# A change to a kernel

A Trainium2 kernel in raw Bass. Each change is traced through the code before it is run; then its result is given, and at the end why.

## The inputs

The reference program's inputs, by name, type and shape:

~~~text
x: float32 [8, 100, 512]
ctx_1024: float32 [8, 722, 512]
L0_xattn_Wq: float32 [512, 512]
L0_xattn_bq: float32 [512]
L0_xattn_Wk: float32 [512, 512]
L0_xattn_bk: float32 [512]
L0_xattn_Wv: float32 [512, 512]
L0_xattn_bv: float32 [512]
L0_xattn_Wo: float32 [512, 512]
L0_xattn_bo: float32 [512]
L0_ffn_theta: float32 [512, 512]
L0_ffn_phi: float32 [512, 512]
L0_ffn_theta_noise: float32 [512, 512]
L0_ffn_phi_noise: float32 [512, 512]
~~~

## The kernel

This version passes the check below. Parts that the changes do not touch are left out, as marked.

~~~python
from contextlib import ExitStack
import concourse.bass as bass
from concourse import mybir
F32 = mybir.dt.float32
BF16 = mybir.dt.bfloat16
F16 = mybir.dt.float16
I32 = mybir.dt.int32
ALU = mybir.AluOpType
ACT = mybir.ActivationFunctionType
AX = mybir.AxisListType.X
AXY = mybir.AxisListType.XY
P = 128
CK = 121
KC = 6
TWO_PI = 6.283185307179586
TWO_PI_HI = 6.28125
TWO_PI_LO = TWO_PI - TWO_PI_HI
ROUND = 1.5 * 2.0 ** 23
PI_BELOW = 3.1415925
W_SCALE = 64.0
# ... lines 21 to 28 stand in the diff
def weave(a, w, every, lead=0):
    for _ in range(lead):
        next(w, None)
    for _ in a:
        for _ in range(every):
            next(w, None)
    for _ in w:
        pass
def build_kernel(nc, x, ctx_in, Wq, bq, Wk, bk, Wv, bv, Wo, bo, theta, phi, theta_noise, phi_noise, out):
    B, L, D = x.shape
    N = 722
    H = 16
    DH = D // H
    DC = D // P
    G = H // DC
    HH = H // 2
    NH = 2 * B
    NP = CK * KC
    HALF = N // 2
    SCALE = float(DH) ** -0.5
    NCAND = 8 * PIECES
    cuts = [N * i // PIECES for i in range(PIECES + 1)]
    assert D == DC * P and tuple(ctx_in.shape[2:]) == (KC, DC, CK)
    PHASES = range(-1, NH + 2)
    two, one, k_use = {}, {}, {}
    for i in PHASES:
# ... lines 55 to 57 left out
        if odd:
            if b < 0:
                use(one, ("xT", 0))
            if b + 1 < B:
                for half in range(2):
                    for m in range(2):
                        use(one, ("k", b + 1, m, half))
                        use(k_use, (b + 1, m, half))
                if b >= 0:
                    use(one, ("xT", b + 1))
# ... lines 68 to 70 left out
            if 0 <= b - 1 < B:
                use(one, ("x2T", b - 1))
                use(one, ("ffn", b - 1, 0))
                use(one, ("ffn", b - 1, 1))
        else:
            if b < B:
                for m in (2, 3):
                    for half in range(2):
                        use(one, ("k", b, m, half))
                        use(k_use, (b, m, half))
# ... lines 81 to 87 left out
        if 0 <= i - 1 < NH:
            use(two, ("tau", i - 1))
# ... lines 90 to 92 left out
        for h in range(G, HH):
# ... lines 94 to 96 left out
    with es:
        def sb(name, shape, dt=F32):
            return es.enter_context(nc.sbuf_tensor(name, shape, dt))
        def sem(name):
            return es.enter_context(nc.semaphore(name))
        wq, wo = sb("wq", [P, DC, D]), sb("wo", [P, DC, D])
        wk2, wv2 = sb("wk2", [P, 2, DC, D], F16), sb("wv2", [P, 2, DC, D], F16)
        wcos, wsin = sb("wcos", [P, DC, D]), sb("wsin", [P, DC, D])
        ctx_f = sb("ctx_f", [P, 3, DC, CK])
        ctx2 = sb("ctx2", [P, 2, DC, NP], F16)
        k_f = sb("k_f", [P, 2, HALF])
        ks = sb("ks", [P, 2, 2, N], F16)
        kst = sb("kst", [P, 3, HH, NP], F16)
        qn = sb("qn", [L, H, 3 * DH], F16)
        qst = sb("qst", [P, 2, H, L], F16)
        tt = sb("tt", [L, HH, 3], F16)
        t_rest = sb("t_rest", [L, 2, HH])
        v = sb("v", [P, 3, KC, D // 2])
# ... lines 115 to 121 stand in the diff
        bk_c, bv_c = sb("bk_c", [P, DC]), sb("bv_c", [P, DC])
        bq2 = sb("bq2", [1, 2, D], F16)
        one16 = sb("one16", [1, L], F16)
        bo_b = sb("bo_b", [L, D])
        xq, xr, x1, att = (sb(n, [L, D]) for n in ("xq", "xr", "x1", "att"))
        sq = sb("sq", [L, 2, D])
        q_f, x2n = sq[:, 0, :], sq[:, 1, :]
# ... lines 129 to 137 stand in the diff
        again_m = sb("again_m", [P, 1])
        again_i = sb("again_i", [P, 1], I32)
        count, inv_count, new_sum, delta = (sb(n, [L, 1]) for n in ("count", "inv_count", "new_sum", "delta"))
# ... lines 141 to 146 stand in the diff
        wv_f = s_flat[:, HH * N:HH * N + DC * D].rearrange("p (c n) -> p c n", c=DC)
        v_flat = v[:, :, :, :].rearrange("p a k n -> p (a k n)")
        noise_c = v_flat[:, 0:DC * D].rearrange("p (c n) -> p c n", c=DC)
        ctx_first = s_flat[:, DC * D:DC * D + 3 * DC * CK].rearrange("p (k c n) -> p k c n", k=3, c=DC)
        noise_s = s_flat[:, HH * N + DC * D:HH * N + 2 * DC * D].rearrange("p (c n) -> p c n", c=DC)
        bq_r = att[0:1, :]
        turns = pT[:, :, :, :].rearrange("p a c n -> p (a c n)")[:, 0:DC * D].rearrange("p (c n) -> p c n", c=DC)
        ring2 = es.enter_context(nc.psum_tensor("ring2", [P, 2, 2, 512], F32))
        ring1 = es.enter_context(nc.psum_tensor("ring1", [P, 3, 512], F32))
        mix_bank = es.enter_context(nc.psum_tensor("mix_bank", [P, 512], F32))
        mix_ps, flag_ps = mix_bank[:, 0:L], mix_bank[0:1, P:P + HH]
        in_xq, in_xr, in_bias, in_bo = (sem(n) for n in ("in_xq", "in_xr", "in_bias", "in_bo"))
        in_ctx = [sem(f"in_ctx{n}") for n in range(3)]
        in_first = [sem(f"in_first{n}") for n in range(3)]
        kst_in = [sem(f"kst_in{n}") for n in range(2)]
        in_wk, in_wq, in_wv, in_wo = (sem(n) for n in ("in_wk", "in_wq", "in_wv", "in_wo"))
        in_angle = [sem("in_theta"), sem("in_phi")]
        stored = sem("stored")
        pool_const, dve_const, bq_ready, four_ready = (sem(n) for n in ("pool_const", "dve_const", "bq_ready", "four_ready"))
        split_ready, weight_step, angle_step, angle_ready, ffn_w = (
            sem(n) for n in ("split_ready", "weight_step", "angle_step", "angle_ready", "ffn_w"))
        two_full, two_read, one_full, one_read = (sem(n) for n in ("two_full", "two_read", "one_full", "one_read"))
# ... lines 169 to 176 stand in the diff
        res_ready, x1_ready, sqsum_ready, root_ready, y_ready = (
            sem(n) for n in ("res_ready", "x1_ready", "sqsum_ready", "root_ready", "y_ready"))
        def seen1(key):
            return one[key] + 1
        def seen2(key):
            return two[key] + 1
        def st_unit(i, g, c):
            return (KC // 2) * (2 * i + g) + c
        block = es.enter_context(nc.Block())
        @block.sync
        def _(sp):
            def weight(dst, src, done):
                sp.dma_start(dst, src.rearrange("(c p) n -> p c n", p=P)).then_inc(done, 16)
# ... lines 190 to 197 left out
            def load_xq(b):
                if b > 0:
                    sp.wait_ge(one_read, seen1(("xT", b - 1)))
# ... lines 201 to 205 left out
            def stack_k(b, m):
                half = 2 * b + m // 2
                n = DC * b + m
                if half >= 3:
                    sp.wait_ge(two_full, two["st", half - 3, 1, KC // 2 - 1] + 1)
                sp.wait_ge(one_read, seen1(("k", b, m, 1)))
                for j in range(G):
                    rows, head = slice(DH * j, DH * (j + 1)), G * (m % 2) + j
                    for at in (0, 2 * DH):
                        sp.dma_start(kst[at:at + DH, half % 3, head, 0:N], ks[rows, n % 2, 0, :]).then_inc(kst_in[n % 2], 16)
                sp.wait_ge(k_lo_ready, k_use[b, m, 1] + 1)
                for j in range(G):
                    rows, head = slice(DH * j, DH * (j + 1)), G * (m % 2) + j
                    sp.dma_start(kst[DH:2 * DH, half % 3, head, 0:N], ks[rows, n % 2, 1, :]).then_inc(kst_in[n % 2], 16)
# ... lines 220 to 226 left out
            for dst, src in ((bk_c, bk), (bv_c, bv)):
                sp.dma_start(dst[:, :], src.rearrange("(m p) -> p m", p=P),
# ... lines 229 to 238 left out
            sp.dma_start(bo_b[:, :], bo.rearrange("(a n) -> a n", a=1).broadcast_to([L, D])).then_inc(in_bo, 16)
# ... lines 240 to 269 left out
        def _(pool):
            pool.memset(ident[:, :], 0.0).then_inc(pool_const, 1)
            pool.wait_ge(pool_const, 1)
            pool.affine_select(out=ident[:, :], in_=ident[:, :], compare_op=ALU.not_equal, fill=1.0,
                               base=0, pattern=[[-1, P]], channel_multiplier=1).then_inc(pool_const, 1)
            pool.wait_ge(pool_const, 2)
            pool.tensor_scalar(ident16[:, :], ident[:, 0:L], 1.0, None, ALU.mult).then_inc(pool_const, 1)
            pool.wait_ge(pool_const, 3)
            pool.memset(ones[:, :], 1.0).then_inc(pool_const, 1)
# ... lines 279 to 281 left out
            pool.memset(kst[0:96, :, :, N:NP], 0.0).then_inc(pool_const, 1)
            pool.wait_ge(pool_const, 6)
            def fours(n):
                pool.memset(kst[96:99, n, :, :], T_SCALE).then_inc(four_ready, 1)
                pool.wait_ge(four_ready, n + 1)
            def low_ctx(b, kc):
# ... lines 288 to 290 left out
                pool.tensor_tensor(ctx2[:, 1, :, at], ctx_f[:, n % 3, :, :], ctx2[:, 0, :, at],
                                   ALU.subtract).then_inc(ctx_lo_ready, 1)
                pool.wait_ge(ctx_lo_ready, n + 1)
            def low_k(b, m, half):
                n, u = DC * b + m, k_use[b, m, half]
                at = slice(HALF * half, HALF * (half + 1))
                pool.wait_ge(one_read, seen1(("k", b, m, half)))
                pool.tensor_tensor(ks[:, n % 2, 1, at], k_f[:, u % 2, :], ks[:, n % 2, 0, at],
                                   ALU.subtract).then_inc(k_lo_ready, 1)
                pool.wait_ge(k_lo_ready, u + 1)
            def low_q(b):
                pool.wait_ge(one_read, seen1(("q", b)))
                pool.tensor_tensor(qn[:, :, 2 * DH:3 * DH], q_f.rearrange("p (h d) -> p h d", h=H),
                                   qn[:, :, 0:DH], ALU.subtract).then_inc(q_lo_ready, 1)
                pool.wait_ge(q_lo_ready, b + 1)
            def residual(b):
# ... lines 307 to 309 left out
                pool.tensor_tensor(xr[:, :], xr[:, :], bo_b[:, :], ALU.add).then_inc(res_ready, 1)
                pool.wait_ge(res_ready, b + 1)
            def attended_x(b):
# ... lines 313 to 315 left out
                pool.tensor_tensor(x1[:, :], att[:, :], xr[:, :], ALU.add).then_inc(x1_ready, 1)
                pool.wait_ge(x1_ready, b + 1)
            def sum_squares(b):
                pool.wait_ge(one_read, seen1(("ffn", b, 1)))
                pool.tensor_tensor(sq[:, 1, :], sq[:, 0, :], sq[:, 1, :], ALU.add).then_inc(sqsum_ready, 1)
                pool.wait_ge(sqsum_ready, b + 1)
            def y_of(b):
                pool.wait_ge(root_ready, b + 1)
                pool.tensor_tensor(att[:, :], x1[:, :], sq[:, 0, :], ALU.add).then_inc(y_ready, 1)
                pool.wait_ge(y_ready, b + 1)
            def split_tau(i):
                n = 5 * i
# ... lines 328 to 334 stand in the diff
                pool.tensor_tensor(t_rest[:, 1, :], t_rest[:, 0, :], tt[:, :, 0], ALU.subtract).then_inc(tau_step, 1)
                pool.wait_ge(tau_step, n + 3)
                pool.tensor_scalar(tt[:, :, 1], t_rest[:, 1, :], 1.0, None, ALU.mult).then_inc(tau_step, 1)
                pool.wait_ge(tau_step, n + 4)
                pool.tensor_tensor(tt[:, :, 2], t_rest[:, 1, :], tt[:, :, 1], ALU.subtract).then_inc(tau_step, 1)
                pool.wait_ge(tau_step, n + 5)
                pool.sem_inc(tau_split, 1)
            pool.wait_ge(in_bias, 48)
            pool.tensor_scalar(bq_r, bq_r, W_SCALE, None, ALU.mult).then_inc(bq_ready, 1)
            pool.wait_ge(bq_ready, 1)
            pool.tensor_scalar(bq2[:, 0, :], bq_r, 1.0, None, ALU.mult).then_inc(bq_ready, 1)
            pool.wait_ge(bq_ready, 2)
            pool.tensor_tensor(bq2[:, 1, :], bq_r, bq2[:, 0, :], ALU.subtract).then_inc(bq_ready, 1)
            pool.wait_ge(bq_ready, 3)
            for i in PHASES:
                b, odd = divmod(i, 2)
                attended = 0 <= i - 1 < NH
                if odd:
# ... lines 353 to 355 left out
                    if attended:
# ... lines 357 to 365 left out
                else:
# ... lines 367 to 369 left out
                    if attended:
# ... lines 371 to 386 left out
        def _(pe):
# ... lines 388 to 397 left out
            def three_terms(psum, lhs, w, done):
                for c in range(DC):
                    for n, (i, j) in enumerate(((0, 0), (0, 1), (1, 0))):
                        last = nc.tensor.matmul(psum, lhs(c, i), w(c, j), start=(c == 0 and n == 0),
                                                stop=(c == DC - 1 and n == 2))
                    if c == DC - 1:
                        last.then_inc(done, 1)
                    yield
            def k_of(b, m, half):
                if m == 0 and b == 0 and half == 0:
                    pe.wait_ge(split_ready, 1)
                pe.wait_ge(ctx_lo_ready, KC * b + KC // 2 * (half + 1))
                psum = slot1(("k", b, m, half))[:, 0:HALF]
                yield from three_terms(psum, lambda c, i: wk2[:, i, c, m * P:(m + 1) * P],
                                       lambda c, j: ctx2[:, j, c, half * HALF:(half + 1) * HALF], one_full)
            def v_of(b, kc):
# ... lines 414 to 416 left out
                yield from three_terms(psum, lambda c, i: ctx2[:, i, c, kc * CK:(kc + 1) * CK],
                                       lambda c, j: wv2[:, j, c, :], one_full)
            def transpose_x(key, src):
                psum = slot1(key)
                for c in range(DC):
                    last = nc.tensor.transpose(psum[:, c * L:(c + 1) * L], src[:, c * P:(c + 1) * P], ident[0:L, 0:L])
                last.then_inc(one_full, 1)
            def xT_of(b):
                pe.wait_ge(xn_ready, b + 1)
                transpose_x(("xT", b), xq)
                yield
            def q_of(b):
# ... lines 429 to 431 left out
                pe.wait_ge(one_read, seen1(("xT", b)))
                psum = slot1(("q", b))[0:L, :]
                for c in range(DC):
                    nc.tensor.matmul(psum, xT[:, c, :], wq[:, c, :], start=(c == 0), stop=False)
                    yield
                nc.tensor.matmul(psum, one16[:, :], bq2[:, 0, :], start=False, stop=False)
                nc.tensor.matmul(psum, one16[:, :], bq2[:, 1, :], start=False, stop=True).then_inc(one_full, 1)
                yield
            def o_of(b):
                if b == 0:
                    pe.wait_ge(in_wo, 16)
                pe.wait_ge(aT_ready, DC * (b + 1))
                psum = slot1(("o", b))[0:L, :]
                for c in range(DC):
                    last = nc.tensor.matmul(psum, aT[:, c, :], wo[:, c, :], start=(c == 0), stop=(c == DC - 1))
                    if c == DC - 1:
                        last.then_inc(one_full, 1)
                    yield
            def ffn_of(b):
                pe.wait_ge(x2n_ready, b + 1)
                transpose_x(("x2T", b), x2n)
                yield
                if b == 0:
                    pe.wait_ge(ffn_w, 2)
                pe.wait_ge(one_read, seen1(("x2T", b)))
                for n, w in enumerate((wcos, wsin)):
                    psum = slot1(("ffn", b, n))[0:L, :]
                    for c in range(DC):
                        last = nc.tensor.matmul(psum, x2T[:, c, :], w[:, c, :], start=(c == 0), stop=(c == DC - 1))
                        if c == DC - 1:
                            last.then_inc(one_full, 1)
# ... lines 463 to 469 stand in the diff
                    if h % G == 0:
                        n = DC * b + 2 * part + h // G
                        pe.wait_ge(kst_in[n % 2], 16 * 3 * G * (n // 2 + 1))
                    if h == 0:
                        pe.wait_ge(two_read, seen2(("qT", b, part)))
                    psum = slot2(("s", i, h))
                    for half in range(2):
                        last = nc.tensor.matmul(psum[0:L, half, 0:HALF], qst[0:3 * DH, b % 2, HH * part + h, :],
                                                kst[0:3 * DH, i % 3, h, half * HALF:(half + 1) * HALF],
                                                start=True, stop=True)
                    last.then_inc(two_full, 1)
                    yield
            def transpose_q(b):
                pe.wait_ge(q_lo_ready, b + 1)
                for part in range(2):
                    psum = slot2(("qT", b, part))
                    for h in range(HH):
                        last = nc.tensor.matmul(psum[0:3 * DH, h // G, (h % G) * L:(h % G + 1) * L],
                                                qn[:, HH * part + h, :], ident16[0:L, :], start=True, stop=True)
                    last.then_inc(two_full, 1)
                    yield
            def mix(i, g, c2):
                if c2 == 0:
                    pe.wait_ge(aT_ready, 2 * i + g)
# ... lines 494 to 496 left out
                for c in range(2):
                    kc = 2 * c2 + c
                    for j in range(G):
                        last = nc.tensor.matmul(mix_ps[DH * j:DH * (j + 1), :],
# ... lines 501 to 503 left out
                last.then_inc(mix_done, 1)
            def attend(i):
                b, part = divmod(i, 2)
                pe.wait_ge(tau_split, i + 1)
                pe.wait_ge(verified, i + 1)
                if i < 3:
                    pe.wait_ge(four_ready, i + 1)
                psum = slot2(("tau", i))
                for h in range(HH):
                    last = nc.tensor.matmul(psum[96:99, h // G, (h % G) * L:(h % G + 1) * L], tt[:, h, :],
                                            ident16[0:L, :], start=True, stop=True)
                last.then_inc(two_full, 1)
                yield
                pe.wait_ge(two_read, seen2(("tau", i)))
                before = None
                for g in range(2):
                    for c2 in range(KC // 2):
                        psum = slot2(("st", i, g, c2))
                        for c in range(2):
                            kc = 2 * c2 + c
                            for j in range(G):
                                last = nc.tensor.matmul(psum[0:CK, c, j * L:(j + 1) * L],
                                                        kst[0:99, i % 3, G * g + j, kc * CK:(kc + 1) * CK],
                                                        qst[0:99, b % 2, HH * part + G * g + j, :],
                                                        start=True, stop=True)
                        last.then_inc(two_full, 1)
                        yield
                        if before:
                            mix(*before)
                            yield
                        before = (i, g, c2)
                mix(*before)
                yield
            def chain(*parts):
                for part in parts:
                    yield from part
            def run(steps, n):
                for _ in range(n):
                    next(steps, None)
            pe.wait_ge(pool_const, 6)
            for i in PHASES:
                b, odd = divmod(i, 2)
                attended, scored = 0 <= i - 1 < NH, i + 1 < NH
                early = scores(i + 1, range(G)) if scored else iter(())
                late = scores(i + 1, range(G, HH)) if scored else iter(())
                units = attend(i - 1) if attended else iter(())
                if odd:
# ... lines 551 to 559 stand in the diff
                    fill = ffn_of(b - 1) if 0 <= b - 1 < B else iter(())
                    run(fill, 5)
# ... lines 562 to 584 stand in the diff
                    if b > 0:
                        run(o_of(b - 1), 4)
        @block.scalar
        def _(act):
            def full1(key):
                act.wait_ge(one_full, one[key] + 1)
                return ring1[:, one[key] % 3, :]
            def full2(key):
# ... lines 593 to 596 left out
            def k_of(b, m, half):
                n, u = DC * b + m, k_use[b, m, half]
                src = full1(("k", b, m, half))[:, 0:HALF]
                at = slice(HALF * half, HALF * (half + 1))
                if n >= 2 and half == 0:
                    act.wait_ge(kst_in[n % 2], 16 * 3 * G * (n // 2))
                nc.scalar.activation(ks[:, n % 2, 0, at], src, ACT.Identity, bias=bk_c[:, m:m + 1],
                                     scale=1.0 / W_SCALE)
                if u >= 2:
                    act.wait_ge(k_lo_ready, u - 1)
                nc.scalar.activation(k_f[:, u % 2, :], src, ACT.Identity, bias=bk_c[:, m:m + 1],
                                     scale=1.0 / W_SCALE).then_inc(one_read, 1)
# ... lines 609 to 629 left out
            def xT_of(b):
                copy(xT[:, :, :], full1(("xT", b))[:, 0:DC * L].rearrange("p (m l) -> p m l", m=DC))\
# ... lines 632 to 642 left out
            def qT_of(b):
                for part in range(2):
# ... lines 645 to 647 left out
                    dst = qst[0:3 * DH, b % 2, HH * part:HH * (part + 1), :]
# ... lines 649 to 654 left out
            def ln_sd(b, mv, sd, stat, done):
                act.wait_ge(stat, b + 1)
                nc.scalar.activation(sd[:, 0:1], mv[:, 1:2], ACT.Sqrt, bias=eps_t[:, :]).then_inc(done, 1)
            def x2T_of(b):
                copy(x2T[:, :, :], full1(("x2T", b))[:, 0:DC * L].rearrange("p (m l) -> p m l", m=DC))\
# ... lines 660 to 670 left out
            def score(i, h):
                src = full2(("s", i, h))
                if h == 0 and i == 1:
                    act.wait_ge(angle_step, 7)
                if h == 0 and i >= 2:
                    act.wait_ge(verified, i - 1)
                copy(S[0:L, HH * (i % 2) + h, :].rearrange("p (a n) -> p a n", a=2),
                     src[0:L, :, 0:HALF]).then_inc(two_read, 1)
            def mixed(i, g):
# ... lines 680 to 696 stand in the diff
                dst = qst[96:99, b % 2, HH * part:HH * (part + 1), :]
                copy(dst.rearrange("p (a j) l -> p a (j l)", a=2), src).then_inc(two_read, 1)
                if i == 0:
                    act.wait_ge(angle_ready, 2)
                for g in range(2):
                    for c2 in range(KC // 2):
                        u = st_unit(i, g, c2)
                        src = full2(("st", i, g, c2))[0:CK, :, 0:G * L]
                        if u >= 3:
                            act.wait_ge(mix_done, u - 2)
                        nc.scalar.activation(pT[0:CK, u % 3, :, :], src, ACT.Relu).then_inc(two_read, 1)
# ... lines 708 to 710 left out
            def run(steps, n):
                for _ in range(n):
                    next(steps, None)
            for dst, src, done in ((wk_f, Wk, in_wk), (wq[:, :, :], Wq, in_wq)):
                act.dma_start(dst, src.rearrange("(c p) n -> p c n", p=P)).then_inc(done, 16)
            act.wait_ge(dve_const, 1)
            ln_sd(0, mv1, sd1, ln1_stat, ln1_sd)
            for kc in range(KC):
                high_ctx(0, kc)
            act.wait_ge(in_bias, 48)
# ... lines 721 to 727 stand in the diff
                    if b + 1 < B:
                        k_of(b + 1, 0, 0)
# ... lines 730 to 750 stand in the diff
                        square(b - 1, 0)
                    if scored:
                        for h in range(G):
                            score(i + 1, h)
                            if h == 2 and 0 <= b - 1 < B:
                                square(b - 1, 1)
                    elif 0 <= b - 1 < B:
                        square(b - 1, 1)
                    if attended:
                        attend(i - 1)
                    if scored:
                        for h in range(G, HH):
                            score(i + 1, h)
                else:
                    if b < B:
                        k_of(b, 2, 0)
# ... lines 767 to 785 stand in the diff
                        ln_sd(b + 1, mv1, sd1, ln1_stat, ln1_sd)
                    if i == 2:
                        for n, w in enumerate((wcos, wsin)):
                            act.wait_ge(angle_ready, n + 1)
                            nc.scalar.activation(w[:, :, :], w[:, :, :], ACT.Sin).then_inc(ffn_w, 1)
                    for h in range(G):
                        if scored:
                            score(i + 1, h)
                        if h == 2 and b < B:
                            v_of(b, 3)
                    if attended:
                        attend(i - 1)
                    for h in range(G, HH):
# ... lines 799 to 806 left out
        def _(dve):
            done = [0]
            def after(n):
                dve.wait_ge(step, n)
            def counted(ins):
                ins.then_inc(step, 1)
                done[0] += 1
                return done[0]
            def stats(b, src, st, mv, stat):
                n = counted(nc.vector.bn_stats(st[:, :], src[:, :]))
                after(n)
                nc.vector.bn_aggr(mv[:, :], st[:, :]).then_inc(stat, 1)
            def normalise(b, src, mv, sd, dst, sd_done, ready):
                dve.wait_ge(sd_done, b + 1)
                n = counted(nc.vector.reciprocal(sd[:, 1:2], sd[:, 0:1]))
                after(n)
                nc.vector.tensor_scalar(dst, src[:, :], mv[:, 0:1], sd[:, 1:2],
                                        ALU.subtract, ALU.mult).then_inc(ready, 1)
            def ln1_stats(b):
                dve.wait_ge(in_xq, 16 * (b + 1))
                stats(b, xq, st1, mv1, ln1_stat)
            def ln1_apply(b):
                normalise(b, xq, mv1, sd1, xq[:, :], ln1_sd, xn_ready)
            def maxes(i, h):
                dve.wait_ge(two_read, seen2(("s", i, h)))
                for n in range(PIECES):
# ... lines 833 to 854 stand in the diff
                    after(n_mask)
                    n_fold = counted(nc.vector.tensor_tensor(fold[:, :, 2:2 + E // 2], over[:, :, 0:E // 2],
                                                             over[:, :, E // 2:E], ALU.add))
                    after(n_dif)
                    counted(nc.vector.reduce_sum(f_sum[:, :], dif[:, :, 0:E], AX))
                    after(n_fold)
                    n_count = counted(nc.vector.reduce_sum(n_over[:, :], fold[:, :, 0:2 + E // 2], AX))
                    after(n_count)
                    n = counted(nc.vector.reciprocal(step_t[:, :], n_over[:, :]))
                    after(n)
# ... lines 865 to 874 stand in the diff
                dve.wait_ge(fix, n + 1)
                nc.vector.reciprocal(inv_count[:, :], count[:, :]).then_inc(fix, 1)
                dve.wait_ge(fix, n + 2)
                nc.vector.scalar_tensor_tensor(delta[:, :], total, -1.0, inv_count[:, :],
                                               ALU.add, ALU.mult).then_inc(fix, 1)
# ... lines 880 to 894 stand in the diff
                nc.vector.transpose(againT[:, :], again[:, :]).then_inc(fix, 1)
                dve.wait_ge(fix, n + 2)
                nc.vector.reduce_max(again_m[:, :], againT[:, :], AX).then_inc(fix, 1)
                dve.wait_ge(fix, n + 3)
                nc.vector.tensor_copy(again_i[:, :], again_m[:, :]).then_inc(fix, 1)
                dve.wait_ge(fix, n + 4)
                left = [dve.value_load(again_i[32 * q:32 * q + 1, 0:1], min_val=0, max_val=1) for q in range(P // 32)]
                with dve.If(left[0] + left[1] + left[2] + left[3] > 0):
                    with dve.Fori(0, NEWTON_MAX) as _:
                        dve.sem_clear(fix)
# ... lines 905 to 911 stand in the diff
                nc.vector.tensor_tensor(t_rest[:, 1, :], t_rest[:, 0, :], tt[:, :, 0], ALU.subtract).then_inc(fix, 1)
                dve.wait_ge(fix, 3)
                nc.vector.tensor_scalar(tt[:, :, 1], t_rest[:, 1, :], 1.0, None, ALU.mult).then_inc(fix, 1)
                dve.wait_ge(fix, 4)
                nc.vector.tensor_tensor(tt[:, :, 2], t_rest[:, 1, :], tt[:, :, 1], ALU.subtract).then_inc(fix, 1)
                dve.wait_ge(fix, 5)
            def settle(i):
                dve.sem_clear(check_step)
                dve.wait_ge(flag_sum, i + 1)
                nc.vector.scalar_tensor_tensor(flag_bits[:, :], flag_ps, 0.0, bit[:, :], ALU.is_gt, ALU.mult,
                                               accum_out=flag_code[:, :]).then_inc(check_step, 1)
                dve.wait_ge(check_step, 1)
                nc.vector.tensor_copy(flag_i[:, :], flag_code[:, :]).then_inc(check_step, 1)
                dve.wait_ge(check_step, 2)
                todo = dve.value_load(flag_i[0:1, 0:1], min_val=0, max_val=2 ** HH - 1)
                with dve.If(todo > 0):
                    dve.wait_ge(tau_split, i + 1)
                    for h in range(HH):
                        with dve.If((todo >> h) & 1 > 0):
                            refine(i, h)
                    split_again(i)
                dve.sem_inc(verified, 1)
# ... lines 934 to 940 left out
            def angles(i, w, noise, shift):
# ... lines 942 to 947 left out
                link(nc.vector.scalar_tensor_tensor(w[:, :, :], w[:, :, :], shift, noise, ALU.add, ALU.add))
                yield
                link(nc.vector.tensor_scalar(turns, w[:, :, :], 1.0 / TWO_PI, ROUND, ALU.mult, ALU.add))
                link(nc.vector.tensor_scalar(turns, turns, ROUND, None, ALU.subtract))
                link(nc.vector.scalar_tensor_tensor(w[:, :, :], turns, -TWO_PI_HI, w[:, :, :], ALU.mult, ALU.add))
                link(nc.vector.scalar_tensor_tensor(w[:, :, :], turns, -TWO_PI_LO, w[:, :, :], ALU.mult, ALU.add))
                link(nc.vector.tensor_scalar(w[:, :, :], w[:, :, :], PI_BELOW, -PI_BELOW, ALU.min, ALU.max))
                dve.sem_inc(angle_ready, 1)
                yield
            def low_ctx(kc):
                at = slice(CK * kc, CK * (kc + 1))
                src = ctx_f[:, kc, :, :] if kc < 3 else ctx_first[:, kc - 3, :, :]
                dve.wait_ge(ctx_hi_ready, kc + 1)
                nc.vector.tensor_tensor(ctx2[:, 1, :, at], src, ctx2[:, 0, :, at], ALU.subtract).then_inc(ctx_lo_ready, 1)
            def split_weight(n, w2, w_f, loaded):
                dve.wait_ge(loaded, 16)
                nc.vector.tensor_scalar(w2[:, 0, :, :], w_f, W_SCALE, None, ALU.mult).then_inc(weight_step, 1)
                dve.wait_ge(weight_step, n + 1)
# ... lines 966 to 972 stand in the diff
                 counted(nc.vector.memset(fold[:, :, 0:2], TINY))][-1]
            after(n)
            ln1_stats(0)
            ln1_apply(0)
            split_weight(0, wk2, wk_f, in_wk)
            for kc in range(KC):
                low_ctx(kc)
            cosine, sine = angles(0, wcos, noise_c, TWO_PI / 4), angles(1, wsin, noise_s, 0.0)
            next(cosine)
            next(cosine)
            next(sine)
            split_weight(1, wv2, wv_f, in_wv)
            for i in range(NH):
# ... lines 986 to 998 stand in the diff
                    next(sine)
            settle(NH - 1)
            ln2_stats(B - 1)
            ln2_apply(B - 1)
_INS = ["x", "ctx_1024", "L0_xattn_Wq", "L0_xattn_bq", "L0_xattn_Wk", "L0_xattn_bk", "L0_xattn_Wv", "L0_xattn_bv",
        "L0_xattn_Wo", "L0_xattn_bo", "L0_ffn_theta", "L0_ffn_phi", "L0_ffn_theta_noise", "L0_ffn_phi_noise"]
def kernel(**inputs):
    import numpy as np
# ... lines 1007 to 1010 left out
    for name in _INS:
        a = np.asarray(inputs[name])
        if name == "ctx_1024":
            a = np.pad(a, ((0, 0), (0, CK * KC - a.shape[1]), (0, 0)))
            a = a.reshape(a.shape[0], KC, CK, -1, P).transpose(0, 4, 1, 3, 2)
# ... lines 1016 to 1022 left out
~~~

## The check

Each version is built for the chip and then run in the instruction-level simulator with its race detector on. The run must end, and the outputs must be finite and agree with the reference within bounds. A version can fail by a data race, a semaphore race, a deadlock, NaN or inf, wrong values, a read of memory that it has not written, or a refusal by the build. The simulator fills memory that was never written with NaN and refuses most reads of bytes that still belong to an earlier tile.

## Change 1, to the kernel above

~~~diff
--- before.py
+++ after.py
@@ -21,8 +21,8 @@
 T_SCALE = 4.0
 LN_EPS = 1e-5
 SUM_TOL = 1e-5
-PIECES = 12
-RANKS = (3, 5, 8, 8)
+PIECES = 16
+RANKS = (2, 4, 6, 8)
 NEWTON_MAX = 28
 TINY = 2.0 ** -20
 SCRATCH = 2048
@@ -115,7 +115,7 @@
         S = sb("S", [P, H, N])
         pT = sb("pT", [P, 3, 2, G * L])
         aT = sb("aT", [P, DC, L])
-        xT, x2T = sb("xT", [P, DC, L]), sb("x2T", [P, DC, L])
+        xT = x2T = sb("xT", [P, DC, L])
         ident = sb("ident", [P, P])
         ident16 = sb("ident16", [P, L], F16)
         ones = sb("ones", [L, 1])
@@ -129,9 +129,9 @@
         cand = sb("cand", [L, HH, NCAND])
         dif, over = sb("dif", [L, HH, NCAND]), sb("over", [L, HH, NCAND], BF16)
         fold = sb("fold", [L, HH, 2 + NCAND // 2], BF16)
-        neg_tau = sb("neg_tau", [L, 2, HH])
-        f_sum, step_t, n_over, row_sum, excess = (sb(n, [L, HH]) for n in ("f_sum", "step_t", "n_over", "row_sum", "excess"))
-        zero, above = sb("zero", [L, 1]), sb("above", [L, 1])
+        tau = sb("tau", [L, 2, HH])
+        f_sum, step_t, n_over, n_now, n_edge = (sb(n, [L, HH]) for n in ("f_sum", "step_t", "n_over", "n_now", "n_edge"))
+        zero, minus = sb("zero", [L, 1]), sb("minus", [L, 1])
         bit, flag_bits = sb("bit", [1, HH]), sb("flag_bits", [1, HH])
         flag_code, flag_i = sb("flag_code", [1, 1]), sb("flag_i", [1, 1], I32)
         again, againT = sb("again", [P, 32]), sb("againT", [P, 32])
@@ -141,6 +141,7 @@
         eps_t = sb("eps_t", [L, 1])
         st1, mv1, sd1 = sb("st1", [L, 6]), sb("mv1", [L, 2]), sb("sd1", [L, 2])
         st2, mv2, sd2 = sb("st2", [L, 6]), sb("mv2", [L, 2]), sb("sd2", [L, 2])
+        relu_row = dif[:, :, :].rearrange("p g n -> p (g n)")[:, 0:N]
         mask_row = over[:, :, :].rearrange("p g n -> p (g n)")[:, 0:N]
         s_flat = S[:, :, :].rearrange("p h n -> p (h n)")
         wk_f = s_flat[:, 0:DC * D].rearrange("p (c n) -> p c n", c=DC)
@@ -169,8 +170,8 @@
         ctx_hi_ready, ctx_lo_ready, k_lo_ready, q_lo_ready = (
             sem(n) for n in ("ctx_hi_ready", "ctx_lo_ready", "k_lo_ready", "q_lo_ready"))
         mix_done, aT_ready = sem("mix_done"), sem("aT_ready")
-        tau_ready, relu_done, flag_ready, flag_sum, verified, tau_step, tau_split = (
-            sem(n) for n in ("tau_ready", "relu_done", "flag_ready", "flag_sum", "verified", "tau_step", "tau_split"))
+        tau_ready, flag_ready, flag_sum, verified, tau_step, tau_split = (
+            sem(n) for n in ("tau_ready", "flag_ready", "flag_sum", "verified", "tau_step", "tau_split"))
         step, fix, check_step = sem("step"), sem("fix"), sem("check_step")
         ln1_stat, ln1_sd, xn_ready = sem("ln1_stat"), sem("ln1_sd"), sem("xn_ready")
         ln2_stat, ln2_sd, x2n_ready = sem("ln2_stat"), sem("ln2_sd"), sem("x2n_ready")
@@ -328,7 +329,7 @@
                 pool.wait_ge(tau_ready, i + 1)
                 if i > 0:
                     pool.wait_ge(two_full, two["tau", i - 1] + 1)
-                pool.tensor_scalar(t_rest[:, 0, :], neg_tau[:, i % 2, :], 1.0 / T_SCALE, None, ALU.mult).then_inc(tau_step, 1)
+                pool.tensor_scalar(t_rest[:, 0, :], tau[:, i % 2, :], -1.0 / T_SCALE, None, ALU.mult).then_inc(tau_step, 1)
                 pool.wait_ge(tau_step, n + 1)
                 pool.tensor_scalar(tt[:, :, 0], t_rest[:, 0, :], 1.0, None, ALU.mult).then_inc(tau_step, 1)
                 pool.wait_ge(tau_step, n + 2)
@@ -463,7 +464,9 @@
                         yield
             def sum_flags(i):
                 pe.wait_ge(flag_ready, i + 1)
-                nc.tensor.matmul(flag_ps, ones[:, :], excess[:, :], start=True, stop=True).then_inc(flag_sum, 1)
+                nc.tensor.matmul(flag_ps, ones[:, :], n_over[:, :], start=True, stop=False)
+                nc.tensor.matmul(flag_ps, minus[:, :], n_now[:, :], start=False, stop=False)
+                nc.tensor.matmul(flag_ps, ones[:, :], n_edge[:, :], start=False, stop=True).then_inc(flag_sum, 1)
             def scores(i, heads):
                 b, part = divmod(i, 2)
                 for h in heads:
@@ -551,9 +554,13 @@
                     if b < 0:
                         run(xT_of(0), 1)
                     if b + 1 < B:
-                        for half in range(2):
-                            for m in range(2):
-                                run(k_of(b + 1, m, half), 4)
+                        run(k_of(b + 1, 0, 0), 4)
+                        run(k_of(b + 1, 1, 0), 4)
+                    if attended:
+                        sum_flags(i - 1)
+                    if b + 1 < B:
+                        run(k_of(b + 1, 0, 1), 4)
+                        run(k_of(b + 1, 1, 1), 4)
                         if b >= 0:
                             run(xT_of(b + 1), 1)
                         run(q_of(b + 1), 5)
@@ -562,23 +569,23 @@
                     if b + 1 < B:
                         run(transpose_q(b + 1), 2)
                     run(early, 2)
-                    if attended:
-                        sum_flags(i - 1)
                     run(fill, 4)
                     run(early, 2)
                     run(units, 15)
                     run(late, 4)
                 else:
                     if b < B:
-                        for m in (2, 3):
-                            for half in range(2):
-                                run(k_of(b, m, half), 4)
+                        run(k_of(b, 2, 0), 4)
+                        run(k_of(b, 2, 1), 4)
+                    if attended:
+                        sum_flags(i - 1)
+                    if b < B:
+                        run(k_of(b, 3, 0), 4)
+                        run(k_of(b, 3, 1), 4)
                     fill = chain(*[v_of(b, kc) for kc in range(KC)]) if b < B else iter(())
                     run(fill, 12)
                     run(early, 2)
                     run(fill, 4)
-                    if attended:
-                        sum_flags(i - 1)
                     run(early, 2)
                     run(units, 15)
                     weave(late, fill, 2)
@@ -680,17 +687,6 @@
                 act.wait_ge(mix_done, KC // 2 * (2 * i + g + 1))
                 m = 2 * (i % 2) + g
                 nc.scalar.activation(aT[:, m, :], mix_ps, ACT.Identity, bias=bv_c[:, m:m + 1]).then_inc(aT_ready, 1)
-            def check(i):
-                act.wait_ge(tau_ready, i + 1)
-                for h in range(HH):
-                    row = S[0:L, HH * (i % 2) + h, :]
-                    nc.scalar.activation(row, row, ACT.Relu, bias=neg_tau[:, i % 2, h:h + 1],
-                                         accum_out=row_sum[:, h:h + 1]).then_inc(relu_done, 1)
-                    if h == HH - 1:
-                        act.wait_ge(relu_done, HH * (i + 1))
-                        nc.scalar.activation(excess[:, :], row_sum[:, :], ACT.Relu,
-                                             bias=above[:, :]).then_inc(flag_ready, 1)
-                    yield
             def attend(i):
                 b, part = divmod(i, 2)
                 src = full2(("tau", i))[96:99, :, 0:G * L]
@@ -721,7 +717,6 @@
             for i in PHASES:
                 b, odd = divmod(i, 2)
                 attended, scored = 0 <= i - 1 < NH, i + 1 < NH
-                checks = check(i - 1) if attended else iter(())
                 if odd:
                     if b < 0:
                         xT_of(0)
@@ -730,21 +725,16 @@
                         k_of(b + 1, 1, 0)
                     if 0 <= b - 1 < B:
                         ln_sd(b - 1, mv2, sd2, ln2_stat, ln2_sd)
-                    run(checks, 2)
                     if b + 1 < B:
                         k_of(b + 1, 0, 1)
-                    run(checks, 1)
                     if b + 1 < B:
                         k_of(b + 1, 1, 1)
                         if b >= 0:
                             xT_of(b + 1)
-                    run(checks, 2)
                     if b + 1 < B:
                         q_of(b + 1)
-                    run(checks, 2)
                     if 0 <= b - 1 < B:
                         x2T_of(b - 1)
-                    run(checks, 1)
                     if b + 1 < B:
                         qT_of(b + 1)
                     if 0 <= b - 1 < B:
@@ -767,19 +757,14 @@
                         k_of(b, 2, 1)
                     if 0 <= b - 2 < B:
                         root(b - 2)
-                    run(checks, 2)
                     if b < B:
                         k_of(b, 3, 0)
-                    run(checks, 1)
                     if b < B:
                         k_of(b, 3, 1)
-                    run(checks, 1)
                     if b < B:
                         v_of(b, 0)
-                    run(checks, 2)
                     if b < B:
                         v_of(b, 1)
-                    run(checks, 2)
                     if b < B:
                         v_of(b, 2)
                     if b + 1 < B:
@@ -833,22 +818,20 @@
                     last = nc.vector.max(cand[:, h, 8 * n:8 * n + 8],
                                          S[0:L, HH * (i % 2) + h, cuts[n]:cuts[n + 1]])
                 return counted(last)
-            def thresholds(i, found, between):
-                t = neg_tau[:, i % 2, :]
+            def thresholds(i, found):
+                t = tau[:, i % 2, :]
                 t4 = t.rearrange("p (g a c) -> p g a c", a=1, c=1)
                 pieces = cand[:, :, :].rearrange("p g (n r) -> p g n r", r=8)
                 after(found)
                 n = counted(nc.vector.tensor_reduce(f_sum[:, :], pieces[:, :, :, 0:2], AXY, ALU.add))
                 after(n)
-                n = counted(nc.vector.tensor_scalar(t, f_sum[:, :], -1.0, -1.0 / (2 * PIECES), ALU.add, ALU.mult))
+                n = counted(nc.vector.tensor_scalar(t, f_sum[:, :], -1.0, 1.0 / (2 * PIECES), ALU.add, ALU.mult))
                 for turn, ranks in enumerate(RANKS):
-                    if turn == 1:
-                        between()
                     E = PIECES * ranks
                     after(n)
                     n = counted(nc.vector.tensor_tensor(
                         dif[:, :, 0:E].rearrange("p g (n r) -> p g n r", r=ranks), pieces[:, :, :, 0:ranks],
-                        t4.broadcast_to([L, HH, PIECES, ranks]), ALU.add))
+                        t4.broadcast_to([L, HH, PIECES, ranks]), ALU.subtract))
                     after(n)
                     n_mask = counted(nc.vector.tensor_scalar(over[:, :, 0:E], dif[:, :, 0:E], 0.0, None, ALU.is_ge))
                     n_dif = counted(nc.vector.tensor_scalar(dif[:, :, 0:E], dif[:, :, 0:E], 0.0, None, ALU.max))
@@ -865,10 +848,21 @@
                     n = counted(nc.vector.scalar_tensor_tensor(step_t[:, :], f_sum[:, :], -1.0, step_t[:, :],
                                                                ALU.add, ALU.mult))
                     after(n)
-                    last = nc.vector.tensor_tensor(t, t, step_t[:, :], ALU.subtract)
+                    last = nc.vector.tensor_tensor(t, t, step_t[:, :], ALU.add)
                     if turn < len(RANKS) - 1:
                         n = counted(last)
                 last.then_inc(tau_ready, 1)
+                dve.wait_ge(tau_ready, i + 1)
+                n = counted(nc.vector.tensor_tensor(
+                    over[:, :, :].rearrange("p g (n r) -> p g n r", r=8), pieces,
+                    t4.broadcast_to([L, HH, PIECES, 8]), ALU.is_ge))
+                after(n)
+                n_edge_at = counted(nc.vector.tensor_reduce(
+                    n_edge[:, :], over[:, :, :].rearrange("p g (n r) -> p g n r", r=8)[:, :, :, 7], AX, ALU.add))
+                n = counted(nc.vector.tensor_tensor(fold[:, :, 2:2 + NCAND // 2], over[:, :, 0:NCAND // 2],
+                                                    over[:, :, NCAND // 2:NCAND], ALU.add))
+                after(n)
+                nc.vector.reduce_sum(n_now[:, :], fold[:, :, :], AX).then_inc(flag_ready, 1)
             def newton(p, t, n, total):
                 nc.vector.tensor_scalar(mask_row, p, 0.0, None, ALU.is_gt, ALU.add,
                                         accum_out=count[:, :]).then_inc(fix, 1)
@@ -880,15 +874,18 @@
                 dve.wait_ge(fix, n + 3)
                 nc.vector.tensor_scalar(delta[:, :], delta[:, :], 0.0, None, ALU.max).then_inc(fix, 1)
                 dve.wait_ge(fix, n + 4)
-                nc.vector.tensor_tensor(t, t, delta[:, :], ALU.subtract).then_inc(fix, 1)
+                nc.vector.tensor_tensor(t, t, delta[:, :], ALU.add).then_inc(fix, 1)
                 nc.vector.scalar_tensor_tensor(p, p, delta[:, :], zero[:, :].broadcast_to([L, N]),
                                                ALU.subtract, ALU.max, accum_out=new_sum[:, :]).then_inc(fix, 1)
                 dve.wait_ge(fix, n + 6)
                 return n + 6
             def refine(i, h):
-                p, t = S[0:L, HH * (i % 2) + h, :], neg_tau[:, i % 2, h:h + 1]
+                p, t = relu_row, tau[:, i % 2, h:h + 1]
                 dve.sem_clear(fix)
-                n = newton(p, t, 0, row_sum[:, h:h + 1])
+                nc.vector.scalar_tensor_tensor(p, S[0:L, HH * (i % 2) + h, :], t, zero[:, :].broadcast_to([L, N]),
+                                               ALU.subtract, ALU.max, accum_out=new_sum[:, :]).then_inc(fix, 1)
+                dve.wait_ge(fix, 1)
+                n = newton(p, t, 1, new_sum[:, :])
                 n = newton(p, t, n, new_sum[:, :])
                 nc.vector.tensor_scalar(again[0:L, 0:1], new_sum[:, :], 1.0 + SUM_TOL, None, ALU.is_gt).then_inc(fix, 1)
                 dve.wait_ge(fix, n + 1)
@@ -905,7 +902,7 @@
                         newton(p, t, 0, new_sum[:, :])
             def split_again(i):
                 dve.sem_clear(fix)
-                nc.vector.tensor_scalar(t_rest[:, 0, :], neg_tau[:, i % 2, :], 1.0 / T_SCALE, None, ALU.mult).then_inc(fix, 1)
+                nc.vector.tensor_scalar(t_rest[:, 0, :], tau[:, i % 2, :], -1.0 / T_SCALE, None, ALU.mult).then_inc(fix, 1)
                 dve.wait_ge(fix, 1)
                 nc.vector.tensor_scalar(tt[:, :, 0], t_rest[:, 0, :], 1.0, None, ALU.mult).then_inc(fix, 1)
                 dve.wait_ge(fix, 2)
@@ -966,7 +963,7 @@
                 nc.vector.scalar_tensor_tensor(w2[:, 1, :, :], w_f, W_SCALE, w2[:, 0, :, :],
                                                ALU.mult, ALU.subtract).then_inc(split_ready, 1)
             nc.vector.memset(eps_t[:, :], LN_EPS).then_inc(dve_const, 1)
-            nc.vector.memset(above[:, :], -(1.0 + SUM_TOL)).then_inc(dve_const, 1)
+            nc.vector.memset(minus[:, :], -1.0).then_inc(dve_const, 1)
             for h in range(HH):
                 counted(nc.vector.memset(bit[:, h:h + 1], float(2 ** h)))
             n = [counted(nc.vector.memset(again[:, :], 0.0)), counted(nc.vector.memset(zero[:, :], 0.0)),
@@ -986,13 +983,15 @@
                 b, odd = divmod(i, 2)
                 for h in range(HH):
                     found = maxes(i, h)
+                    if h == 2 and i > 0:
+                        settle(i - 1)
                     if h == 1 and odd and b >= 1:
                         ln2_stats(b - 1)
                     if h == 4 and odd and b >= 1:
                         ln2_apply(b - 1)
                     if h == 4 and not odd and b + 1 < B:
                         ln1_stats(b + 1)
-                thresholds(i, found, lambda: settle(i - 1) if i > 0 else None)
+                thresholds(i, found)
                 if not odd and b + 1 < B:
                     ln1_apply(b + 1)
                 if i == 0:
~~~

### Trace

1. The diff, hunk by hunk.
 - PIECES 12→16 and RANKS (2,4,6,8), so NCAND 96→128.
 - `xT = x2T`, one buffer.
 - `neg_tau`→`tau`; `row_sum`, `excess`, `above`→`n_now`, `n_edge`, `minus`.
 - `relu_row` is a view of `dif`; `relu_done` is dropped.
 - Pool `split_tau` reads `tau` times -1/T_SCALE.
 - PE `sum_flags` becomes three matmuls into `flag_ps`, and moves forward among the k units.
 - ACT `check` and all `run(checks, ..)` go.
 - DVE `thresholds` flips sign, adds counts and increments `flag_ready` itself.
 - `newton`, `refine` and `split_again` follow the new sign.
 - `minus` memset; `settle(i-1)` moves to h == 2 of `maxes(i)`.

2. Does it fit? DH = 32 (3*DH = 96), so D = 512, DC = G = 4, HH = 8. Growth per partition: `cand` 1024, `dif` 1024, `over` 512, `fold` 256, in all 2816 bytes; one `xT` of 16L goes. The sum of the new version is 206,808 + 196L bytes before padding. `turns` needs 24L >= 2048, so L >= 86. At L = 100 the sum is 226,408. The Trainium skill gives 224 KiB = 229,376 active; less 2048, if `SCRATCH` is the reserve, leaves 227,328. The use of SCRATCH is in left-out lines, so nothing printed shows an overflow.

3. Can the shared `xT` be overwritten early? ACT in an odd phase: `xT_of(b+1)`, `q_of(b+1)`, `x2T_of(b-1)`. ACT's q copy follows `one_full` of q, hence the last matmul that reads xT. The next `xT_of` is two phases later, after both `square` calls consumed the ffn slots. Closed by that order.

4. Thresholds: E = 32, 64, 96, 128, all even; cuts are 45 or 46 wide, at least 8. `t` starts at (sum - 1)/32 over two ranks of 16 pieces, a lower bound; `dif` = x - t; the step (sum - 1)/count is added. Signs agree. The last turn's `n_over` reduces `fold[0:66]`, and `n_now` reduces the same 66 columns, both with two TINY entries, so equal masks cancel. `n_edge` counts eighth entries still at or above tau, which covers a piece with more than eight. A negative difference in one row could mask another, but tau rises from below, so only rounding could do that.

5. Are the counts ready for PE? `after(n)` follows both the `n_edge` reduce and the fold add; the last reduce increments `flag_ready`. `n_over` was waited for by `after(n_count)`. `minus` is written by DVE before `after(n)` at the start, on the same strict FIFO engine. The next write of `n_over` is in `thresholds(i+1)`, after `settle(i)` waits for `flag_sum` i+1. Closed.

6. `refine`: the first instruction makes `fix` 1, `newton(p,t,1,..)` returns 7, the second 13, the test waits 14. `relu_row` and `mask_row` take 722 of 1024 elements. Settling at h == 2 precedes `thresholds(i+1)`, so neither `dif` nor `over` is in use. S of i is not overwritten until `verified`, since `score(i+2)` waits for i+1. `split_again` waits for `tau_split`, and Pool's next split needs the later `tau_ready`.

7. Deadlock? PE phase j stops at `sum_flags(j-1)` for thresholds(j-1). Those need scores(j-1), issued in phase j-2, and `flag_sum` from phase j-1. `settle(j-1)` at h == 2 needs scores(j) heads 0..2, issued in phase j-1. `ln2_stats` at h == 1 needs `o_of` from the phase before. No cycle.

8. The removed block: which order went with `check`? `mix_ps, flag_ps = mix_bank[:, 0:L], mix_bank[0:1, P:P + HH]` are one PSUM bank, both in quadrant 0. ACT reads `mix_ps` in `mixed` with `.then_inc(aT_ready, 1)`; PE writes `flag_ps` in `sum_flags`. Formerly `flag_ready` was raised by an ACT instruction placed after ACT's `attend(i-1)` of the preceding phase, so the flag write followed every earlier `mixed`. Now DVE raises it, without reference to ACT. Is the last `mixed(.,1)` of a phase still ahead of the next phase's flag matmul?

9. Middle trips. After an even phase with b > 0, `o_of(b-1)` waits `aT_ready` DC*b, which includes the last `mixed`. After an odd phase with late scores, head 6 reuses head 4's slot of the two-slot ring; the slot wait is in left-out lines, but ACT copies head 4 after `attend`, so reuse implies the `mixed` is past. Both close.

10. Last trip: phase NH-1 is odd, with i+1 = NH, so `scored` is false and `late` is empty. PE ends it with `mix(NH-2, 1, 2)`. Phase NH has b = B: no k units, so `sum_flags(NH-1)` is next and its one wait is `flag_ready` >= NH. That comes from thresholds(NH-1) on DVE, which ran from `settle(NH-2)` onward. The same settle released `attend(NH-2)`, so both run side by side. The wait `aT_ready` 2i+g covers `mixed(NH-2,1)` only at `mix(NH-1,0,0)`, which comes after the flag matmuls.

11. So nothing orders ACT's read of `mix_ps` for (NH-2, 1) with PE's write of `flag_ps`. The bytes are disjoint, but the Trainium skill's PSUM page makes a TensorE write and a ScalarE read of one bank and quadrant a collision whatever the columns, and calls for a semaphore guard by bank. DVE's remaining maxes and four turns probably take longer than the attend, so a detector that looks only at actual overlap could miss it.

12. Weighing: arithmetic, slots, counts and progress close. The open place is the bank shared by `mix_ps` and `flag_ps` in phase NH, whose order left with the ACT check. The forecast is a data race on the PSUM bank; a pass remains possible if the check compares bytes or actual times only.

Verdict before the run: it fails with a data race (chance of passing: 42 in 100).

### Result

The version failed with a data race.

~~~text
PsumBankConflict: PSUM bank conflict (core 0): PE WRITE(mix_bank) and the earlier Activation READ(mix_bank) both use PSUM bank 7, partitions 0-31, and nothing orders them: the earlier instruction is Activation instruction #636 and engine PE is only synchronized with Activation instructions through #635.
Prior Instruction I-7193 : ACT Activation wait:S[mix_done]>=90 out=[dt.float32@aT_set+100:[[400, 128], [1, 100]]] in=[dt.float32@mix_bank_set:[[512, 128], [1, 100]], dt.float32@bv_c_set+1:[[4, 128], [1, 1]], 1, 0] func=ActivationFunctionType.Identity  update:S[aT_ready]++1
Current Instruction I-5654 :  PE Matmult wait:S[flag_ready]>=16 out=[dt.float32@mix_bank_set+128:[[512, 1], [1, 8]]] in=[dt.float32@n_over_set:[[8, 100], [1, 8]], dt.float32@ones_set:[[1, 100], [1, 1]]] start_tensor_calc=True stop_tensor_calc=False tile_size=(128, 32) tile_position=(0, 0) 
~~~

## Trying a fix

Steps 8, 10 and 11 found it. ACT's wait `mix_done` >= 90 is `mixed(14, 1)`, Activation #636; PE's wait `flag_ready` >= 16 is `sum_flags(15)`. PE knows ACT only through #635. Repair can supply `aT_ready` >= 30, which is 2 * i for i = 15.

~~~diff
--- before.py
+++ after.py
@@ -465,4 +465,5 @@
             def sum_flags(i):
                 pe.wait_ge(flag_ready, i + 1)
+                pe.wait_ge(aT_ready, 2 * i)
                 nc.tensor.matmul(flag_ps, ones[:, :], n_over[:, :], start=True, stop=False)
                 nc.tensor.matmul(flag_ps, minus[:, :], n_now[:, :], start=False, stop=False)
~~~

The wait holds the flag matmuls of i until `mixed(i - 1, 1)` has raised `aT_ready` to 2 * i. PE issued the `mix` that it needs one phase earlier, so no cycle is seen, and for i = 0 the wait is for zero, as `mix(0, 0, 0)` already has. Later increments follow `verified` and so this wait. The remaining risk is a fault in the last phases, or in the new counts' values, that this message hid. Chance of passing: 86 in 100.

The patched version passed the check.

The pass confirms that the added wait closes the reported fault. It does not show how the patched version behaves on a chip, where it was not run. The patch cures the fault with a real order between the two engines and keeps the whole change. It gives up only the overlap of the flag matmuls with the preceding half's last `mixed`. The forecast's "no cycle is seen" rests in part on left-out lines, which hold the `mixed` calls; the run bears it out.

## Why change 1 failed

The rule is in the message and on the Trainium skill's PSUM page alike: a TensorE write and a ScalarE read of one bank and quadrant need an order between them, even at different columns. Before the change, ACT's own queue gave that order, because `check` raised `flag_ready` behind the preceding phase's `attend`. By that page a chip would raise a collision, and ACT could read wrong data, if the two met in time.

The trace in hindsight. Steps 8 to 11 decided it: the lost order, the phases where it survives, and phase NH, where it does not.

Step 2 left space open, because the use of the reserve stands in left-out lines. The message shows L as 100, and the build did produce a program, so space is settled.

The doubt in step 11 about a detector that sees actual overlap only is settled: the message goes by synchronisation and bank, not by time or bytes. Step 9 rested on left-out slot waits for the odd phases; the patched version makes the order explicit in every phase that has an earlier `mixed`.

To carry over. When a semaphore's increment moves to another engine, list what the old engine's queue position also ordered, and check PSUM tensors sharing a bank and quadrant, above all in the last phases where the other waits fall away.
